# A change to a kernel

A Trainium2 kernel in Tile. Each change is traced through the code before it is run; then its result is given, and at the end why.

## The inputs

From the reference program:

~~~python
kernel_name = 'mk_seq_postln_d2_jaxref_r8_f2ff04'
~~~

The reference program's inputs, by name, type and shape:

~~~text
L0_attn_x: float32 [2, 1024, 128]
L0_attn_Wq: float32 [128, 128]
L0_attn_bq: float32 [128]
L0_attn_Wk: float32 [128, 128]
L0_attn_bk: float32 [128]
L0_attn_Wv: float32 [128, 1024]
L0_attn_bv: float32 [1024]
L0_attn_gamma: float32 [128]
L0_attn_beta: float32 [128]
L0_ffn_w1_w: float32 [512, 128]
L0_ffn_w1_s: float32 [512]
L0_ffn_w2_w: float32 [512, 128]
L0_ffn_w2_s: float32 [512]
L0_ffn_h1_w: float32 [512, 512]
L0_ffn_h1_s: float32 [512]
L0_ffn_h2_w: float32 [512, 512]
L0_ffn_h2_s: float32 [512]
L0_ffn_w3_w: float32 [128, 512]
L0_ffn_w3_s: float32 [128]
L1_attn_Wq: float32 [128, 128]
L1_attn_Wk: float32 [128, 128]
L1_attn_Wv: float32 [128, 128]
L1_attn_conv_q: float32 [128, 4]
L1_attn_conv_k: float32 [128, 4]
L1_attn_conv_v: float32 [128, 4]
L1_attn_Wb: float32 [128, 4]
L1_attn_fir_short: float32 [4, 32, 3]
L1_attn_fir_long: float32 [4, 32, 31]
L1_attn_Wg: float32 [128, 4]
L1_attn_bg: float32 [4]
L1_attn_Wl: float32 [128, 12]
L1_attn_bl: float32 [12]
L1_attn_log_temp: float32 [4]
L1_attn_rms_w: float32 [32]
L1_attn_Wo: float32 [128, 128]
L1_ffn_k0: bool [256, 512]
L1_ffn_k1: bool [512, 512]
L1_ffn_k2: bool [512, 128]
L1_ffn_s0: float32 []
L1_ffn_s1: float32 []
L1_ffn_s2: float32 []
~~~

## The kernel

This version passes the check below. Parts that the changes do not touch are left out, as marked.

~~~python
from contextlib import ExitStack
import concourse.bass as bass
import concourse.tile as tile
from concourse import mybir
from concourse._compat import with_exitstack
F32 = mybir.dt.float32
F32R = mybir.dt.float32r
U8 = mybir.dt.uint8
AF = mybir.ActivationFunctionType
ALU = mybir.AluOpType
AX = mybir.AxisListType
MARK = None
PPB, LEAD, OFF, S1, S2 = 6, 16, 2, 3, 2
ATT_US = 0.01
XJ = {"0": 2, "l": 1, "1": 2}
PLAN = [
    [("0", 0), ("0", 1), ("0", 2), ("1", 0), ("1", 2)],
    [("l", 0), ("l", 2)],
    [("0", 3), ("1", 1), ("1", 3)],
    [("l", 1), ("l", 3)],
]
GROUPS = [(0, 0), (0, 1), (1, 0), (1, 1)]
C_GAMMA, C_BETA, C_BQK = 0, 1, 2
C_W1S, C_W2S, C_H1S, C_H2S, C_W3S = 4, 8, 12, 16, 20
C_CQ, C_CK, C_CV, C_FS, C_RMS, C_LT, C_GB, C_S0, C_S1, C_S2, C_M16, C_EV, C_OD = 21, 25, 29, 33, 36, 37, 38, 39, 40, 41, 42, 43, 44
NSMALL = 45
M_LQ, M_LK, M_LV, M_LG, M_ID, M_QK0, M_QK1, M_WO = range(8)
@with_exitstack
def body(ctx: ExitStack, tc: tile.TileContext, A, out, dbg=None):
    nc = tc.nc
    PS = bass.MemoryType.PSUM
    def mark(label):
        if MARK:
            MARK(nc, label)
    def pool(name, bufs=1, space=None, stack=ctx, **kw):
        if space is not None:
            kw["space"] = space
        return stack.enter_context(tc.tile_pool(name=name, bufs=bufs, **kw))
    const = pool("const")
    dram = pool("dram", 1, bass.MemoryType.DRAM)
    sm = pool("sm", 2)
    keep = pool("keep", 2)
    class Work:
        turn = 0
    def ffn_bufs(nm, banks, stack, wb=3, **kw):
        F = Work()
        F.nm = "f" + nm
        F.wb = wb
        F.ps = [pool(f"psf{nm}", banks, PS, stack, **kw)]
        F.big = pool(f"big{nm}", 1, None, stack, **kw)
        return F
    def l1_bufs(nm, banks, stack, tb=4, **kw):
        L = Work()
        L.nm = "l" + nm
        L.tb = tb
        L.ps = [pool(f"psl{nm}", banks, PS, stack, **kw)]
        L.p = pool(f"l1p{nm}", 1, None, stack, **kw)
        L.kqi = None
        return L
    def kqi(L):
        L.kqi = L.p.tile([128, 16, 96], F32, tag="kqi", name=f"kqi{nm}")
        nc.gpsimd.tensor_copy(L.kqi[:, :, 64:96], masks[:, 32:64].unsqueeze(1).to_broadcast([128, 16, 32]))
    def bcast(ap, n):
        return ap.unsqueeze(len(ap.shape)).to_broadcast(list(ap.shape) + [n])
    def bank(F, shape):
        F.turn += 1
        return F.ps[F.turn % len(F.ps)].tile(shape, F32, tag="ps", name="ps")
    small = const.tile([128, NSMALL], F32, name="small")
    mats = const.tile([128, 5, 128], F32, name="mats")
    masks = const.tile([128, 96], F32, name="masks")
    ident = mats[:, M_ID, :]
    mhalf = const.tile([128, 16], F32, name="mhalf")
    nc.gpsimd.memset(mhalf, -0.5)
    wg = const.tile([128, 3, 128], F32, name="wg")
    bqk = const.tile([128, 2], F32, name="bqk")
    biasv = const.tile([128, 128], F32, name="biasv")
    wo = const.tile([128, 128], F32, name="wo")
    w1h = const.tile([128, 4], F32, name="w1h")
    w12 = const.tile([128, 4], F32, name="w12")
    cvh = const.tile([128, 12], F32, name="cvh")
    gsc = const.tile([128, 2], F32, name="gsc")
    s2x = const.tile([128, 2], F32, name="s2x")
    eye16 = const.tile([128, 16, 16], F32, name="eye16")
    wd = dram.tile([14, 128, 2, 4, 128], F32R, name="wd")
    def sc(i, n=1):
        return small[:, i:i + n]
    FA = ffn_bufs("a", 1, ctx)
    LA = l1_bufs("a", 1, ctx, 3)
    actx = ctx.enter_context(ExitStack())
    AT = Work()
    AT.nm = "at"
    AT.ps = [pool("ps1", S1, PS, actx)]
    ps2 = pool("ps2", S2, PS, actx)
    psv = pool("psv", 1, PS, actx)
    xp = pool("xp", 1, None, actx)
    stk = pool("stk", 1, None, actx)
    pp = pool("pp", PPB, None, actx)
    qk_stacks, vas = [], []
    def pin(ins):
        return tc.keep_in_program_order(ins)
    def prep_stacks(g):
        q = stk.tile([128, 1024], F32R, name=f"q{g}")
        ks = [stk.tile([128, 1024], F32R, name=f"k{g}{e}") for e in range(2)]
        for e in range(2):
            nc.gpsimd.memset(ks[e][96 * e:98, :].bitcast(F32), float(e))
            nc.gpsimd.memset(ks[e][96 - 96 * e:97, :].bitcast(F32), 1.0 - e)
        qk_stacks.append((q, ks))
    def prep_vas():
        for g in range(2):
            va = stk.tile([128, 8, 4, 32], F32, name=f"va{g}")
            nc.gpsimd.memset(va, 0.0)
            nc.gpsimd.memset(va[:, :, :, 16:17], 1.0)
            vas.append(va)
    wtmp = FA.big.tile([128, 3, 128], F32, tag="act", name="wtmp")
    def prep_qk():
        mark("prep")
        nc.gpsimd.tensor_scalar(wg[:, 0:2, :], wtmp[:, 0:2, :], sc(C_GAMMA), 0.0, ALU.mult, ALU.add)
        pb = bank(AT, [128, 2])
        nc.tensor.matmul(pb[:, 0:1], wtmp[:, 0, :], sc(C_BETA), start=True, stop=True)
        nc.tensor.matmul(pb[:, 1:2], wtmp[:, 1, :], sc(C_BETA), start=True, stop=True)
        nc.vector.tensor_tensor(bqk, pb, sc(C_BQK, 2), ALU.add)
    def prep_v():
        mark("prep")
        wv = FA.big.tile([128, 1024], F32, tag="ahi", name="wv")
        nc.sync.dma_start(out=wv, in_=A["wv"])
        bv = FA.big.tile([1, 1024], F32, tag="alo", name="bv")
        nc.sync.dma_start(out=bv, in_=A["bv"])
        nc.sync.dma_start(out=masks, in_=A["masks"])
        wv8 = sm.tile([128, 128], F32, name="wv8", bufs=1)
        nc.vector.tensor_reduce(wv8, wv.rearrange("p (c i) -> p c i", i=8), AX.X, ALU.add)
        bv8 = sm.tile([1, 128], F32, name="bv8", bufs=1)
        nc.vector.tensor_reduce(bv8, bv.rearrange("p (c i) -> p c i", i=8), AX.X, ALU.add)
        nc.gpsimd.tensor_scalar(wg[:, 2, :], wv8, sc(C_GAMMA), 0.0, ALU.mult, ALU.add)
        betar = sm.tile([128, 128], F32, name="betar", bufs=1)
        nc.gpsimd.tensor_copy(betar, sc(C_BETA).to_broadcast([128, 128]))
        ones1 = sm.tile([1, 128], F32, name="ones1", bufs=1)
# ... lines 137 to 139 left out
    def prep_bv(betar, wv8, ones1, bv8):
        mark("prep")
        pb2 = bank(AT, [128, 128])
        nc.tensor.matmul(pb2, betar, wv8, start=True, stop=False)
        nc.tensor.matmul(pb2, ones1, bv8, start=False, stop=True)
        nc.scalar.copy(biasv, pb2)
    def prep_rest():
        mark("weights")
        for c in range(11):
            raw = FA.big.tile([128, 512], F32, tag="u", name="raw", bufs=2)
            nc.sync.dma_start(out=raw, in_=A["wf"][c])
            w = FA.big.tile([128, 2, 4, 128], F32R, tag="w", name="w", bufs=FA.wb)
# ... lines 152 to 162 left out
        ku4 = FA.big.tile([128, 7, 128], mybir.dt.uint32, tag="act", name="ku4")
        nc.sync.dma_start(out=ku4, in_=A["kb"])
        ku = ku4.bitcast(U8)
        for c in range(3):
            w = FA.big.tile([128, 2, 4, 128], F32R, tag="w", name="w", bufs=FA.wb)
            for i in range(2):
# ... lines 169 to 172 left out
                else:
                    ka = FA.big.tile([128, 4, 128], F32, tag="th", name="ka")
                    nc.gpsimd.tensor_scalar(ka, ku[:, 0, :].rearrange("p (k n) -> p k n", k=4), 2.0, 0.0, ALU.mult, ALU.add)
                    kb = FA.big.tile([128, 4, 128], F32, tag="u", name="kb", bufs=2)
                    nc.gpsimd.tensor_scalar(kb, src, -2.0, 0.0, ALU.mult, ALU.add)
                    nc.gpsimd.tensor_tensor(w[:, i], ka, kb, ALU.add)
            nc.sync.dma_start(out=wd[11 + c].bitcast(F32), in_=w.bitcast(F32))
    def ln_stats(F, y, nt):
        st = sm.tile([128, nt, 6], F32, tag=f"st{F.nm}{nt}", name="st")
        mv = sm.tile([128, nt, 2], F32, tag=f"mv{F.nm}{nt}", name="mv")
        for i in range(nt):
            i1 = nc.vector.bn_stats(st[:, i, :], y[:, i, :])
            if F is AT:
                pin(i1)
        for i in range(nt):
            nc.vector.bn_aggr(mv[:, i, :], st[:, i, :])
        r = sm.tile([128, 3, nt], F32, tag=f"r{F.nm}{nt}", name="r")
        nc.gpsimd.tensor_scalar(r[:, 1, :], mv[:, :, 1], 1e-5, None, ALU.add)
        nc.gpsimd.tensor_tensor(r[:, 1, :], r[:, 1, :], mhalf[:, :nt], ALU.pow)
        nc.gpsimd.tensor_scalar(r[:, 0, :], mv[:, :, 0], -1.0, None, ALU.mult)
        return r
    def ln(F, y, o, nt, both=False):
        r = ln_stats(F, y, nt)
        if both:
            nc.gpsimd.tensor_tensor(r[:, 2, :], r[:, 0, :], r[:, 1, :], ALU.mult)
        for i in range(nt):
            if both and i % 2:
                nc.scalar.activation(o[:, i, :], y[:, i, :], AF.Identity, scale=r[:, 1, i:i + 1], bias=r[:, 2, i:i + 1])
            else:
                i1 = nc.gpsimd.tensor_scalar(o[:, i, :], y[:, i, :], r[:, 0, i:i + 1], r[:, 1, i:i + 1], ALU.add, ALU.mult)
                if both:
                    anchors["pool"] = i1
    def to_feat(F, src):
        p = bank(F, [128, 512])
        for i in range(4):
            nc.tensor.transpose(p[:, i * 128:(i + 1) * 128], src[:, i, :], ident)
        return p
    xhTs, hls = {}, {}
    anchors = {}
    def norm_in(b):
        mark(f"norm_in:{b}")
        xt = xp.tile([128, 8, 128], F32, tag="xt", name="xt")
# ... lines 215 to 221 left out
        if b == 0:
            pin(nc.sync.dma_start(out=mats[:, 0:M_ID, :], in_=A["mats"][:, 0:M_ID, :]))
        xhT = xp.tile([128, 1024], F32, tag="xhT", name="xhT")
        xhTs[b] = xhT
        for i in range(2):
            xi = xt[:, 4 * i:4 * i + 4, :]
            ln(AT, xi, xi, 4, b == 0)
        yield
        mark(f"norm_in:{b}")
        for i in range(2):
            p = to_feat(AT, xt[:, 4 * i:4 * i + 4, :])
            nc.scalar.copy(xhT[:, i * 512:(i + 1) * 512], p)
    def proj(gi):
        b, hg = GROUPS[gi]
        mark(f"stacks:{b}{hg}")
        xhT = xhTs[b]
        hi = xp.tile([128, 1024], F32R, tag="hi", name="hi")
        lo = xp.tile([128, 1024], F32R, tag="lo", name="lo")
# ... lines 240 to 248 left out
    def values(gi):
        b, hg = GROUPS[gi]
        mark(f"stacks:{b}{hg}")
        va = vas[gi % 2]
        p = bank(AT, [128, 8, 64])
        for t in range(8):
            nc.tensor.matmul(p[:, t, :], xhTs[b][:, t * 128:(t + 1) * 128], wg[:, 2, 64 * hg:64 * hg + 64], start=True, stop=True)
        nc.vector.tensor_tensor(va[:, :, :, 0:16], p.rearrange("p t (h d) -> p t h d", d=16),
                                biasv[:, 64 * hg:64 * hg + 64].rearrange("p (h d) -> p h d", d=16).unsqueeze(1).to_broadcast([128, 8, 4, 16]), ALU.add)
    def stacks(u):
        gi, pr = u // 2, u % 2
# ... lines 260 to 272 left out
    def pass1(u):
        q, ks = qk_stacks[u % 3]
        mp = sm.tile([128, 2, 8, 2], F32, tag="mp", name="mp")
# ... lines 276 to 284 left out
        m2 = sm.tile([128, 16], F32, tag="m2", name="m2")
# ... lines 286 to 288 left out
        mr = sm.tile([16, 128], F32R, tag="mr", name="mr")
# ... lines 290 to 293 left out
    def pass2(u):
        gi, pr = u // 2, u % 2
# ... lines 296 to 298 left out
        pv = psv.tile([128, 512], F32, tag="pv", name="pv")
        pend = None
        for t in range(9):
            now = []
            if t < 8:
                for i in range(2):
                    for e in range(2):
                        mark(f"pass2:{u}")
                        s2 = ps2.tile([128, 512], F32, tag="s2", name="s2")
                        nc.tensor.matmul(s2, ks[e][0:98, t * 128:(t + 1) * 128], q[0:98, i * 512:(i + 1) * 512], start=True, stop=True)
                        p = pp.tile([128, 512], F32, tag="p", name="p")
# ... lines 310 to 322 left out
        pvs = xp.tile([128, 512], F32, tag="pvs", name="pvs", bufs=2)
        nc.scalar.copy(pvs, pv)
        post_attn(u, pvs)
    def post_attn(u, pvs):
        gi, pr = u // 2, u % 2
        b, hg = GROUPS[gi]
        mark(f"post:{b}{hg}")
        if pr == 0:
            xs[gi] = keep.tile([128, 4, 128], F32, name=f"x{gi}")
            nc.sync.dma_start(out=xs[gi], in_=A["x"][b, 512 * hg:512 * hg + 512, :].rearrange("(h u) d -> u h d", u=128))
        x1 = xs[gi][:, 2 * pr:2 * pr + 2, :]
        y = xp.tile([128, 2, 128], F32, tag="y", name="y", bufs=2)
# ... lines 335 to 338 left out
        rec = sm.tile([128, 4, 2, 2], F32, tag="rec", name="rec")
# ... lines 340 to 344 left out
    def mm3(p, whi, wlo, ahi, alo, nk):
        for k in range(nk):
            n = 0
            for w, a in ((whi, ahi), (wlo, ahi), (whi, alo)):
                nc.tensor.matmul(p, w(k), a(k), start=(k == 0 and n == 0), stop=(k == nk - 1 and n == 2))
                n += 1
    def wload(F, c):
        w = F.big.tile([128, 2, 4, 128], F32R, tag="w", name="w", bufs=F.wb)
        nc.sync.dma_start(out=w.bitcast(F32), in_=wd[c].bitcast(F32))
        return w
    def t512(F, tag, dt=F32, bufs=1):
        return F.big.tile([128, 512], dt, tag=tag, name=tag, bufs=bufs)
    def t2048(F, tag, dt=F32):
        return F.big.tile([128, 4, 512], dt, tag=tag, name=tag)
    def lo_part(m, lo, src, hi):
        (nc.gpsimd, nc.vector)[m % 2].tensor_tensor(lo, src, hi.bitcast(F32), ALU.subtract)
    def ffn0(F, gi):
        x1 = xs[gi]
        mark("ffn0")
        px = to_feat(F, x1)
        xhl = t2048(F, "act", F32R)
        xhi, xlo = xhl[:, 0, :], xhl[:, 1, :]
        nc.scalar.copy(xhi, px)
        nc.vector.tensor_tensor(xlo, px, xhi.bitcast(F32), ALU.subtract)
        hi, lo = t2048(F, "ahi", F32R), t2048(F, "alo", F32R)
        w1, w2 = wload(F, 0), wload(F, 1)
        for m in range(4):
            pa = bank(F, [128, 512])
            mm3(pa, lambda k: w1[:, 0, m, :], lambda k: w1[:, 1, m, :], lambda k: xhi, lambda k: xlo, 1)
            th = t512(F, "th")
            nc.scalar.activation(th, pa, AF.Tanh, scale=w1h[:, m:m + 1])
            u = t512(F, "u", bufs=2)
            nc.vector.scalar_tensor_tensor(u, th, 1.0, pa, ALU.add, ALU.mult)
            pb_ = bank(F, [128, 512])
            mm3(pb_, lambda k: w2[:, 0, m, :], lambda k: w2[:, 1, m, :], lambda k: xhi, lambda k: xlo, 1)
            nc.vector.scalar_tensor_tensor(u, pb_, w12[:, m:m + 1], u, ALU.mult, ALU.mult)
            nc.scalar.copy(hi[:, m, :], u)
            nc.gpsimd.tensor_tensor(lo[:, m, :], u, hi[:, m, :].bitcast(F32), ALU.subtract)
            yield 2.5
            mark("ffn0")
        for c0, cs in ((2, C_H1S), (6, C_H2S)):
            z, nhi, nlo = t2048(F, "act"), t2048(F, "ahi", F32R), t2048(F, "alo", F32R)
            for m in range(4):
                w = wload(F, c0 + m)
                p = bank(F, [128, 512])
                mm3(p, lambda k: w[:, 0, k, :], lambda k: w[:, 1, k, :], lambda k: hi[:, k, :], lambda k: lo[:, k, :], 4)
                nc.scalar.activation(z[:, m, :], p, AF.Identity, scale=sc(cs + m))
                yield 3.5
                mark("ffn0")
            nc.scalar.activation(z, z, AF.Gelu)
            for m in range(4):
                nc.scalar.copy(nhi[:, m, :], z[:, m, :])
                lo_part(m, nlo[:, m, :], z[:, m, :], nhi[:, m, :])
            hi, lo = nhi, nlo
            yield 5.0
            mark("ffn0")
        w = wload(F, 10)
        p = bank(F, [128, 512])
        mm3(p, lambda k: w[:, 0, k, :], lambda k: w[:, 1, k, :], lambda k: hi[:, k, :], lambda k: lo[:, k, :], 4)
        back(F, p, sc(C_W3S), x1)
        yield 8.0
    def back(F, p, scale, res):
        o = t512(F, "th")
        nc.scalar.activation(o, p, AF.Identity, scale=scale)
        q = bank(F, [128, 4, 128])
        for i in range(4):
            nc.tensor.transpose(q[:, i, :], o[:, i * 128:(i + 1) * 128], ident)
        resln(F, t512(F, "u", bufs=2), q, res)
    def resln(F, y, q, res):
        y = y.rearrange("p (h d) -> p h d", d=128)
        nc.vector.tensor_tensor(y, q, res, ALU.add)
        ln(F, y, res, 4)
    prev = {}
    def order(i1, i0):
        tc.add_manual_dep(i1.ins, i0.ins.name,
                          mybir.DependencyInfo(mybir.DependencyClass.NoSync, mybir.DependencyReason.DATA), reason="psum group")
    def diag(p, lhsT, rhs):
        r = []
        for h in range(4):
            hs = slice(32 * h, 32 * h + 32)
            r.append(nc.tensor.matmul(p(hs), lhsT(hs), rhs(hs), start=True, stop=True, tile_position=(32 * h, 32 * h)))
        return r
    def flat(ap):
        return ap.rearrange("p n g -> p (n g)")
    def l1_attn(L, gi):
        b, hg = GROUPS[gi]
        x2 = xs[gi]
        first = hg == 0
        pb = prev.get(b)
        new = {}
        if L.kqi is None:
            kqi(L)
        kq = L.kqi
        def tmp(name, shape=(128, 512)):
            return L.p.tile(list(shape), F32, tag="tmp", name=name, bufs=L.tb)
        def own(tag, shape, bufs=1):
            return L.p.tile(list(shape), F32, tag=tag, name=tag, bufs=bufs)
        def own_sm(shape, tag):
            return sm.tile(shape, F32, tag=L.nm + tag, name=tag)
        def halo(tag, shape):
            return keep.tile(list(shape), F32, name=f"{tag}{gi}")
        def m(label):
            mark(f"{label}:{b}{hg}")
        C3 = (128, 16, 32)
        m("l1prep")
        px = to_feat(L, x2)
        xT = own("xT", (128, 512))
        nc.scalar.copy(xT, px)
        h3 = halo("h3", (128, 3, 3))
        def conv(w, mi):
            p = bank(L, [128, 512])
            nc.tensor.matmul(p, mats[:, mi, :], xT, start=True, stop=True)
            pj = own("pj", (128, 515), 2)
            if first:
                nc.gpsimd.memset(pj[:, 0:3], 0.0)
            else:
                nc.gpsimd.tensor_copy(pj[:, 0:3], pb["pj"][:, w, :])
            nc.scalar.copy(pj[:, 3:515], p)
            a = tmp("cv")
            nc.vector.tensor_scalar(a, p, cvh[:, 4 * w + 3:4 * w + 4], None, ALU.mult)
            for t in range(3):
                nc.vector.scalar_tensor_tensor(a, pj[:, t:t + 512], cvh[:, 4 * w + t:4 * w + t + 1], a, ALU.mult, ALU.add)
            th = tmp("th")
            nc.scalar.activation(th, a, AF.Tanh)
            nc.gpsimd.tensor_copy(h3[:, w, :], pj[:, 512:515])
            return th, a
        def norm(src, n):
            sq = tmp("sq", C3)
            nc.scalar.activation(sq, src, AF.Square)
            ss = own_sm([128, 16], f"ss{n}")
            nc.vector.tensor_reduce(ss, sq, AX.X, ALU.add)
            nc.gpsimd.tensor_scalar(ss, ss, 1e-6, None, ALU.add)
            nc.gpsimd.tensor_tensor(ss, ss, mhalf, ALU.pow)
            return ss
# ... lines 479 to 484 left out
        ak = own("ak", (128, 16, 64))
        kh = ak[:, :, 32:64]
# ... lines 487 to 493 left out
        nc.scalar.activation(zg, p, AF.Identity, scale=gsc[:, 0:1], bias=gsc[:, 1:2])
        gC = tmp("gC", C3)
        nc.vector.transpose(flat(gC), zg)
        gt = own_sm([128, 16, 2], "gt")
        nc.scalar.activation(gt, gC[:, :, 0:2], AF.Tanh, scale=0.5)
        bet = own_sm([128, 16], "bet")
        nbet = own_sm([128, 16], "nbet")
        wgl = own_sm([128, 16], "wgl")
        wlo_ = own_sm([128, 16], "wlo")
        nc.gpsimd.tensor_scalar(bet, gt[:, :, 0], 0.5, 0.5, ALU.mult, ALU.add)
        nc.gpsimd.tensor_scalar(nbet, gt[:, :, 0], -0.5, -0.5, ALU.mult, ALU.add)
        nc.gpsimd.tensor_scalar(wgl, gt[:, :, 1], 0.5, 0.5, ALU.mult, ALU.add)
        nc.gpsimd.tensor_scalar(wlo_, gt[:, :, 1], -0.5, 0.5, ALU.mult, ALU.add)
        gm = own_sm([128, 16], "gm")
        nc.vector.tensor_reduce(gm, gC[:, :, 2:5], AX.X, ALU.max)
        ge = own_sm([128, 16, 3], "ge")
        nc.vector.tensor_tensor(ge, gC[:, :, 2:5], bcast(gm, 3), ALU.subtract)
        nc.scalar.activation(ge, ge, AF.Exp)
        gs = own_sm([128, 16], "gs")
        nc.vector.tensor_reduce(gs, ge, AX.X, ALU.add)
        nc.vector.reciprocal(gs, gs)
        nc.vector.tensor_tensor(gs, gs, wlo_, ALU.mult)
        nc.vector.tensor_tensor(ge, ge, bcast(gs, 3), ALU.mult)
        yield 5.0
        m("l1prep")
        th, a = conv(0, M_LQ)
        qT = kq[:, :, 32:64]
        nc.vector.scalar_tensor_tensor(qT, th.rearrange("p (n c) -> p n c", c=32), 1.0, a.rearrange("p (n c) -> p n c", c=32), ALU.add, ALU.mult)
        yield 5.0
        m("l1gram")
        an = own("an", C3)
# ... lines 525 to 539 left out
        nm = own("nm", (128, 16, 16))
        nc.gpsimd.tensor_copy(nm, eye16)
        pr = own("pr", (128, 16, 16))
        for k in range(15):
            o = pr[:, 0:15 - k, 0:k + 1]
            nc.vector.tensor_tensor(o, bcast(am[:, k, k + 1:16], k + 1), nm[:, k:k + 1, 0:k + 1].to_broadcast([128, 15 - k, k + 1]), ALU.mult)
            nc.vector.tensor_tensor(nm[:, k + 1:16, 0:k + 1], nm[:, k + 1:16, 0:k + 1], o, ALU.add)
            if k % 5 == 4:
                yield 4.0
                m("l1inv")
        nB = own("nB", C3)
        tt = own("tt", C3)
        for src, dst in ((nm, tt), (nm.rearrange("p i k -> p k i"), nB)):
            xn = tmp("xn", C3)
            nc.gpsimd.tensor_scalar(xn[:, :, 0:16], src, sc(C_EV), 0.0, ALU.mult, ALU.add)
            nc.gpsimd.tensor_scalar(xn[:, :, 16:32], src, sc(C_OD), 0.0, ALU.mult, ALU.add)
            nc.vector.transpose(flat(dst).rearrange("p (b e) -> p e b", e=16), xn)
        yield 4.0
        m("l1v")
        th, a = conv(2, M_LV)
        vT = own("v", (128, 514))
        if first:
            nc.gpsimd.memset(vT[:, 0:2], 0.0)
# ... lines 563 to 567 left out
        vC = own("vC", (128, 17, 32))
        if first:
            nc.gpsimd.memset(vC[:, 0, :], 0.0)
        else:
            nc.gpsimd.tensor_copy(vC[:, 0, :], pb["vC"])
        nc.vector.transpose(flat(vC[:, 1:17, :]), vT[:, 2:514])
        hvC = halo("hvC", (128, 32))
        nc.gpsimd.tensor_copy(hvC, vC[:, 16, :])
        kv = own("kv", (128, 16, 64))
        nc.gpsimd.tensor_tensor(kv[:, :, 0:32], kh, bcast(bet, 32), ALU.mult)
        nc.gpsimd.tensor_tensor(kv[:, :, 32:64], vC[:, 1:17, :], bcast(bet, 32), ALU.mult)
        yield 5.0
        m("l1T")
        p = bank(L, [128, 16, 16])
        for n in range(16):
            diag(lambda s: p[s, n, :], lambda s: an[s, n, :], lambda s: tt[s, n, 16:32])
        vv = own("am", (128, 16, 16))
        nc.scalar.activation(vv, p, AF.Identity, scale=sc(C_M16))
        p = bank(L, [128, 16, 16])
        for n in range(16):
            diag(lambda s: p[s, n, :], lambda s: nB[s, n, :], lambda s: vv[s, n, :])
# ... lines 589 to 591 left out
        wu = own("wu", (128, 16, 64))
        for i in range(2):
            p = bank(L, [128, 8, 64])
            for n in range(8):
                diag(lambda s: p[s, n, :], lambda s: tt[s, 8 * i + n, :], lambda s: kv[s, 8 * i + n, :])
            nc.scalar.copy(wu[:, 8 * i:8 * i + 8, :], p)
        yield 5.0
        m("l1wu")
        qm = own("kv", (128, 16, 64))
        for i in range(2):
            p = bank(L, [128, 8, 64])
            for n in range(8):
                diag(lambda s: p[s, n, :], lambda s: wu[s, 8 * i + n, 0:32], lambda s: ak[s, 8 * i + n, :])
            nc.vector.tensor_tensor(qm[:, 8 * i:8 * i + 8, :], kq[:, 8 * i:8 * i + 8, 32:96], p, ALU.subtract)
        p = bank(L, [128, 16, 32])
        for n in range(16):
            diag(lambda s: p[s, n, :], lambda s: kh[s, n, :], lambda s: wu[s, n, 32:64])
        bb = own("an", C3)
        nc.scalar.copy(bb, p)
        yield 5.0
        m("l1scan")
        sa = own("tt", (128, 17, 32))
        if first:
            nc.gpsimd.memset(sa[:, 0, :], 0.0)
        else:
            nc.gpsimd.tensor_copy(sa[:, 0, :], pb["S"])
        for n in range(16):
            p = bank(L, [128, 32])
            diag(lambda s: p[s, :], lambda s: qm[s, n, 32:64], lambda s: sa[s, n, :])
            nc.vector.tensor_tensor(sa[:, n + 1, :], p, bb[:, n, :], ALU.add)
            if n % 4 == 3:
                yield 3.5
                m("l1scan")
        hS = halo("hS", (128, 32))
        nc.gpsimd.tensor_copy(hS, sa[:, 16, :])
        m("l1fir")
        fs = tmp("fs")
        nc.gpsimd.tensor_scalar(fs, vT[:, 2:514], sc(C_FS + 2), 0.0, ALU.mult, ALU.add)
        for t in range(2):
            f1 = tmp("f1")
            nc.gpsimd.tensor_scalar(f1, vT[:, t:t + 512], sc(C_FS + t), 0.0, ALU.mult, ALU.add)
            nc.gpsimd.tensor_tensor(fs, fs, f1, ALU.add)
        fsC = tmp("fsC", C3)
        nc.vector.transpose(flat(fsC), fs)
        pf = bank(L, [128, 32, 16])
        for hp in range(2):
            v2 = own("pj", (128, 16, 32), 2)
            for e in range(2):
                h = 2 * hp + e
                for j in range(2):
                    nc.sync.dma_start(out=v2[64 * e + 32 * j:64 * e + 32 * j + 32], in_=vC[32 * h:32 * h + 32, j:j + 16, :])
            for d in range(32):
                if d % 16 == 0:
                    toep = own(("xT", "nB")[d // 16], C3)
                    nc.sync.dma_start(out=toep, in_=A["toep"][hp, :, d:d + 16, :])
                for e in range(2):
                    h = 2 * hp + e
                    nc.tensor.matmul(pf[32 * h:32 * h + 32, d, :], toep[64 * e:64 * e + 64, d % 16, :], v2[64 * e:64 * e + 64, :, d],
                                     start=True, stop=True, tile_position=(64 * e, 32 * h))
        lC = tmp("lC", C3)
        nc.vector.tensor_tensor(lC, pf.rearrange("p d n -> p n d"), bcast(ge[:, :, 2], 32), ALU.mult)
        nc.gpsimd.tensor_tensor(fsC, fsC, bcast(ge[:, :, 1], 32), ALU.mult)
        nc.gpsimd.tensor_tensor(lC, lC, fsC, ALU.add)
        v0 = tmp("v0", C3)
        nc.gpsimd.tensor_tensor(v0, vC[:, 1:17, :], bcast(ge[:, :, 0], 32), ALU.mult)
        nc.gpsimd.tensor_tensor(lC, lC, v0, ALU.add)
        qC = tmp("qC", C3)
        nc.vector.transpose(qC, qT)
        rq = norm(qC, "q")
        nc.gpsimd.tensor_tensor(wgl, wgl, rq, ALU.mult)
        m("l1out")
        p = bank(L, [128, 16, 32])
        firsts = [None] * 4
        for n in range(16):
            for h in range(4):
                s = slice(32 * h, 32 * h + 32)
                i1 = nc.tensor.matmul(p[s, n, :], ak[s, n, 0:32], wu[s, n, 32:64], start=(n == 0), stop=False,
                                      tile_position=(32 * h, 32 * h), skip_group_check=True)
                if n == 0:
                    firsts[h] = i1
                else:
                    order(i1, firsts[h])
        for n in range(16):
            for h in range(4):
                s = slice(32 * h, 32 * h + 32)
                nc.tensor.matmul(p[s, n, :], qm[s, n, 0:32], sa[s, n, :], start=False, stop=True,
                                 tile_position=(32 * h, 32 * h), skip_group_check=True)
        oC = tmp("oC", C3)
        nc.vector.tensor_tensor(oC, p, bcast(wgl, 32), ALU.mult)
        nc.vector.tensor_tensor(oC, oC, lC, ALU.add)
        yield 5.0
        m("l1rms")
        sq = tmp("sq", C3)
        nc.scalar.activation(sq, oC, AF.Square)
        rs = own_sm([128, 16], "rs")
        nc.vector.tensor_reduce(rs, sq, AX.X, ALU.add)
        nc.gpsimd.tensor_scalar(rs, rs, 1.0 / 32, 1e-5, ALU.mult, ALU.add)
        nc.gpsimd.tensor_tensor(rs, rs, mhalf, ALU.pow)
        nc.vector.tensor_tensor(oC, oC, bcast(rs, 32), ALU.mult)
        oT = tmp("oT")
        nc.vector.transpose(oT, flat(oC))
        q = bank(L, [128, 4, 128])
        for i in range(4):
            nc.tensor.matmul(q[:, i, :], oT[:, i * 128:(i + 1) * 128], wo, start=True, stop=True)
        resln(L, tmp("y"), q, x2)
        prev[b] = {"pj": h3, "v": hv, "vC": hvC, "S": hS}
        yield 8.0
    def mm2(p, w, ahi, alo, nk):
        for k in range(nk):
            nc.tensor.matmul(p, w(k), ahi(k), start=(k == 0), stop=False)
            nc.tensor.matmul(p, w(k), alo(k), start=False, stop=(k == nk - 1))
    def ffn1(F, gi):
        b, hg = GROUPS[gi]
        x3 = xs[gi]
        mark(f"ffn1:{b}{hg}")
        px = to_feat(F, x3)
        xhl = t2048(F, "act", F32R)
        xhi, xlo = xhl[:, 0, :], xhl[:, 1, :]
        nc.scalar.activation(xhi, px, AF.Identity, scale=sc(C_S0))
        nc.vector.scalar_tensor_tensor(xlo, px, sc(C_S0), xhi.bitcast(F32), ALU.mult, ALU.subtract)
        hi, lo = t2048(F, "ahi", F32R), t2048(F, "alo", F32R)
        ws = [wload(F, 11)]
        for m in range(4):
            p = bank(F, [128, 512])
            mm2(p, lambda k: ws[0][:, 0, m, :], lambda k: xhi, lambda k: xlo, 1)
            nc.scalar.activation(hi[:, m, :], p, AF.Relu)
            nc.vector.scalar_tensor_tensor(lo[:, m, :], p, 0.0, hi[:, m, :].bitcast(F32), ALU.max, ALU.subtract)
            yield 1.2
            mark(f"ffn1:{b}{hg}")
        nhi, nlo, act = t2048(F, "ahi", F32R), t2048(F, "alo", F32R), t2048(F, "act")
        ws += [wload(F, 12), wload(F, 13)]
        for m in range(4):
            w = ws[(m + 1) // 2][:, (m + 1) % 2]
            p = bank(F, [128, 512])
            mm2(p, lambda k: w[:, k, :], lambda k: hi[:, k, :], lambda k: lo[:, k, :], 4)
            nc.scalar.activation(act[:, m, :], p, AF.Relu, scale=s2x[:, 0:1])
            nc.gpsimd.tensor_scalar(nhi[:, m, :], act[:, m, :], 1.0, 0.0, ALU.mult, ALU.add)
            lo_part(m, nlo[:, m, :], act[:, m, :], nhi[:, m, :])
            yield 2.5
            mark(f"ffn1:{b}{hg}")
        p = bank(F, [128, 512])
        w = ws[2][:, 1]
        mm2(p, lambda k: w[:, k, :], lambda k: nhi[:, k, :], lambda k: nlo[:, k, :], 4)
        back(F, p, s2x[:, 1:2], x3)
        nc.sync.dma_start(out=out[b, 512 * hg:512 * hg + 512, :].rearrange("(h u) d -> u h d", u=128), in_=x3)
        yield 8.0
    xs = {}
    NG = len(GROUPS)
    NU = 2 * NG
# ... lines 741 to 774 left out
    def att():
        one = front()
        for n in range(32):
            next(one)
        for n in range(LEAD):
            next(one)
        for u in range(NU):
            for n, _ in enumerate(pass2(u)):
                next(one, None)
                yield ATT_US
            if u % 2:
                ready.add(("a", u // 2))
    def jobs(bufs, todo, extra=None):
        for n, (kind, gi) in enumerate(todo):
            if extra and n == XJ[kind]:
                bufs.ps.append(extra)
            need = {"0": ("a", gi), "l": ("f", gi), "1": ("l", gi)}[kind]
            while need not in ready or (kind == "l" and GROUPS[gi][1] and ("l", gi - 1) not in ready):
                yield None
            yield from {"0": ffn0, "l": l1_attn, "1": ffn1}[kind](bufs, gi)
            if kind in "0l":
                ready.add(({"0": "f", "l": "l"}[kind], gi))
    streams = {"att": att()}
    clock = dict.fromkeys(streams, 0.0)
    while streams:
        nm = min(streams, key=lambda n: clock[n])
        c = next(streams[nm], -1)
        if c == -1:
            del streams[nm]
            if nm == "att":
                actx.close()
                FB = ffn_bufs("b", 2, ctx, 2, reuse_waits="tile")
                LB = l1_bufs("b", 2, ctx, 3, reuse_waits="tile")
                extra = [pool(f"ps{i}", 1, PS, ctx, reuse_waits="tile") for i in range(2)]
                for k, v in (("ffn", jobs(FA, PLAN[0], extra[0])), ("l1", jobs(LA, PLAN[1], extra[1])), ("ffnb", jobs(FB, PLAN[2])), ("l1b", jobs(LB, PLAN[3]))):
                    streams[k] = v
                    clock[k] = clock["att"]
        elif c is None:
            clock[nm] = min([clock[n] for n in streams if n != nm and clock[n] > clock[nm]] or [clock[nm]]) + 0.01
        else:
            clock[nm] += c
def layout(inputs):
# ... lines 817 to 834 left out
    s[:, C_RMS] = np.tile(f["L1_attn_rms_w"], 4)
# ... lines 836 to 855 left out
    mk[:, 0:32] = np.tile(np.triu(np.ones((32, 32), np.float32)), (4, 1))
    mk[:, 32:64] = np.tile(np.eye(32, dtype=np.float32), (4, 1))
    d["masks"] = mk
    d["eye16"] = np.tile(np.eye(16, dtype=np.float32), (128, 1, 1))
# ... lines 860 to 878 left out
def kernel(**inputs):
    import concourse.bacc as _bacc
    from concourse.bass_utils import run_bass_kernel_spmd as _run
    arrays = layout(inputs)
    nc = _bacc.Bacc("TRN2", target_bir_lowering=False, num_devices=1)
    A = {k: nc.dram_tensor(k, a.shape, mybir.dt.from_np(a.dtype), kind="ExternalInput").ap() for k, a in arrays.items()}
    out = nc.dram_tensor("out", (2, 1024, 128), F32, kind="ExternalOutput").ap()
    with tile.TileContext(nc, schedule_with_timeline_sim=True) as tc:
        body(tc, A, out)
    r = _run(nc, [arrays], core_ids=[0])
    return r.results[0]["out"]
~~~

## The check

Each version is built for the chip and then run in the instruction-level simulator with its race detector on. The run must end, and the outputs must be finite and agree with the reference within bounds. A version can fail by a data race, a semaphore race, a deadlock, NaN or inf, wrong values, a read of memory that it has not written, or a refusal by the build. The simulator fills memory that was never written with NaN and refuses most reads of bytes that still belong to an earlier tile. Tile gives a tile its slot at its first write; tiles of one tag take their slots in the order in which the code first writes them, while other ready work may be reordered; a deadlock over slots is found when the kernel is built.

## Change 1, to the kernel above

~~~diff
--- before.py
+++ after.py
@@ -12,6 +12,9 @@
 MARK = None
 PPB, LEAD, OFF, S1, S2 = 6, 16, 2, 3, 2
 ATT_US = 0.01
+TB = 4
+EARLY = {"fa": 2, "la": 1}
+BANKS = (1, 2, 1, 1)
 XJ = {"0": 2, "l": 1, "1": 2}
 PLAN = [
     [("0", 0), ("0", 1), ("0", 2), ("1", 0), ("1", 2)],
@@ -39,7 +42,7 @@
     const = pool("const")
     dram = pool("dram", 1, bass.MemoryType.DRAM)
     sm = pool("sm", 2)
-    keep = pool("keep", 2)
+    keep = pool("keep")
     class Work:
         turn = 0
     def ffn_bufs(nm, banks, stack, wb=3, **kw):
@@ -55,11 +58,7 @@
         L.tb = tb
         L.ps = [pool(f"psl{nm}", banks, PS, stack, **kw)]
         L.p = pool(f"l1p{nm}", 1, None, stack, **kw)
-        L.kqi = None
         return L
-    def kqi(L):
-        L.kqi = L.p.tile([128, 16, 96], F32, tag="kqi", name=f"kqi{nm}")
-        nc.gpsimd.tensor_copy(L.kqi[:, :, 64:96], masks[:, 32:64].unsqueeze(1).to_broadcast([128, 16, 32]))
     def bcast(ap, n):
         return ap.unsqueeze(len(ap.shape)).to_broadcast(list(ap.shape) + [n])
     def bank(F, shape):
@@ -85,7 +84,7 @@
     def sc(i, n=1):
         return small[:, i:i + n]
     FA = ffn_bufs("a", 1, ctx)
-    LA = l1_bufs("a", 1, ctx, 3)
+    LA = l1_bufs("a", 1, ctx, TB)
     actx = ctx.enter_context(ExitStack())
     AT = Work()
     AT.nm = "at"
@@ -177,7 +176,7 @@
                     nc.gpsimd.tensor_scalar(kb, src, -2.0, 0.0, ALU.mult, ALU.add)
                     nc.gpsimd.tensor_tensor(w[:, i], ka, kb, ALU.add)
             nc.sync.dma_start(out=wd[11 + c].bitcast(F32), in_=w.bitcast(F32))
-    def ln_stats(F, y, nt):
+    def ln(F, y, o, nt, eng=None, both=False):
         st = sm.tile([128, nt, 6], F32, tag=f"st{F.nm}{nt}", name="st")
         mv = sm.tile([128, nt, 2], F32, tag=f"mv{F.nm}{nt}", name="mv")
         for i in range(nt):
@@ -186,20 +185,17 @@
                 pin(i1)
         for i in range(nt):
             nc.vector.bn_aggr(mv[:, i, :], st[:, i, :])
-        r = sm.tile([128, 3, nt], F32, tag=f"r{F.nm}{nt}", name="r")
-        nc.gpsimd.tensor_scalar(r[:, 1, :], mv[:, :, 1], 1e-5, None, ALU.add)
-        nc.gpsimd.tensor_tensor(r[:, 1, :], r[:, 1, :], mhalf[:, :nt], ALU.pow)
-        nc.gpsimd.tensor_scalar(r[:, 0, :], mv[:, :, 0], -1.0, None, ALU.mult)
-        return r
-    def ln(F, y, o, nt, both=False):
-        r = ln_stats(F, y, nt)
+        r = sm.tile([128, 2, nt], F32, tag=f"r{F.nm}{nt}", name="r")
+        nc.gpsimd.tensor_scalar(r[:, 0, :], mv[:, :, 1], 1e-5, None, ALU.add)
+        nc.gpsimd.tensor_tensor(r[:, 0, :], r[:, 0, :], mhalf[:, :nt], ALU.pow)
         if both:
-            nc.gpsimd.tensor_tensor(r[:, 2, :], r[:, 0, :], r[:, 1, :], ALU.mult)
+            nc.gpsimd.tensor_tensor(r[:, 1, :], mv[:, :, 0], r[:, 0, :], ALU.mult)
+            nc.gpsimd.tensor_scalar(r[:, 1, :], r[:, 1, :], -1.0, None, ALU.mult)
         for i in range(nt):
             if both and i % 2:
-                nc.scalar.activation(o[:, i, :], y[:, i, :], AF.Identity, scale=r[:, 1, i:i + 1], bias=r[:, 2, i:i + 1])
+                nc.scalar.activation(o[:, i, :], y[:, i, :], AF.Identity, scale=r[:, 0, i:i + 1], bias=r[:, 1, i:i + 1])
             else:
-                i1 = nc.gpsimd.tensor_scalar(o[:, i, :], y[:, i, :], r[:, 0, i:i + 1], r[:, 1, i:i + 1], ALU.add, ALU.mult)
+                i1 = (eng or nc.gpsimd).tensor_scalar(o[:, i, :], y[:, i, :], mv[:, i, 0:1], r[:, 0, i:i + 1], ALU.subtract, ALU.mult)
                 if both:
                     anchors["pool"] = i1
     def to_feat(F, src):
@@ -225,7 +221,7 @@
         xhTs[b] = xhT
         for i in range(2):
             xi = xt[:, 4 * i:4 * i + 4, :]
-            ln(AT, xi, xi, 4, b == 0)
+            ln(AT, xi, xi, 4, None, b == 0)
         yield
         mark(f"norm_in:{b}")
         for i in range(2):
@@ -358,7 +354,7 @@
         return F.big.tile([128, 4, 512], dt, tag=tag, name=tag)
     def lo_part(m, lo, src, hi):
         (nc.gpsimd, nc.vector)[m % 2].tensor_tensor(lo, src, hi.bitcast(F32), ALU.subtract)
-    def ffn0(F, gi):
+    def ffn0(F, gi, late):
         x1 = xs[gi]
         mark("ffn0")
         px = to_feat(F, x1)
@@ -401,19 +397,19 @@
         w = wload(F, 10)
         p = bank(F, [128, 512])
         mm3(p, lambda k: w[:, 0, k, :], lambda k: w[:, 1, k, :], lambda k: hi[:, k, :], lambda k: lo[:, k, :], 4)
-        back(F, p, sc(C_W3S), x1)
+        back(F, p, sc(C_W3S), x1, late)
         yield 8.0
-    def back(F, p, scale, res):
+    def back(F, p, scale, res, late):
         o = t512(F, "th")
         nc.scalar.activation(o, p, AF.Identity, scale=scale)
         q = bank(F, [128, 4, 128])
         for i in range(4):
             nc.tensor.transpose(q[:, i, :], o[:, i * 128:(i + 1) * 128], ident)
-        resln(F, t512(F, "u", bufs=2), q, res)
-    def resln(F, y, q, res):
+        resln(F, t512(F, "u", bufs=2), q, res, late)
+    def resln(F, y, q, res, late):
         y = y.rearrange("p (h d) -> p h d", d=128)
         nc.vector.tensor_tensor(y, q, res, ALU.add)
-        ln(F, y, res, 4)
+        ln(F, y, res, 4, nc.vector if late else nc.gpsimd)
     prev = {}
     def order(i1, i0):
         tc.add_manual_dep(i1.ins, i0.ins.name,
@@ -426,15 +422,12 @@
         return r
     def flat(ap):
         return ap.rearrange("p n g -> p (n g)")
-    def l1_attn(L, gi):
+    def l1_attn(L, gi, late):
         b, hg = GROUPS[gi]
         x2 = xs[gi]
         first = hg == 0
         pb = prev.get(b)
-        new = {}
-        if L.kqi is None:
-            kqi(L)
-        kq = L.kqi
+        side = nc.vector if late else nc.gpsimd
         def tmp(name, shape=(128, 512)):
             return L.p.tile(list(shape), F32, tag="tmp", name=name, bufs=L.tb)
         def own(tag, shape, bufs=1):
@@ -446,6 +439,7 @@
         def m(label):
             mark(f"{label}:{b}{hg}")
         C3 = (128, 16, 32)
+        kq = own("kq", (128, 16, 64))
         m("l1prep")
         px = to_feat(L, x2)
         xT = own("xT", (128, 512))
@@ -461,7 +455,10 @@
                 nc.gpsimd.tensor_copy(pj[:, 0:3], pb["pj"][:, w, :])
             nc.scalar.copy(pj[:, 3:515], p)
             a = tmp("cv")
-            nc.vector.tensor_scalar(a, p, cvh[:, 4 * w + 3:4 * w + 4], None, ALU.mult)
+            if late:
+                nc.scalar.activation(a, p, AF.Identity, scale=cvh[:, 4 * w + 3:4 * w + 4])
+            else:
+                nc.vector.tensor_scalar(a, p, cvh[:, 4 * w + 3:4 * w + 4], None, ALU.mult)
             for t in range(3):
                 nc.vector.scalar_tensor_tensor(a, pj[:, t:t + 512], cvh[:, 4 * w + t:4 * w + t + 1], a, ALU.mult, ALU.add)
             th = tmp("th")
@@ -500,20 +497,20 @@
         nbet = own_sm([128, 16], "nbet")
         wgl = own_sm([128, 16], "wgl")
         wlo_ = own_sm([128, 16], "wlo")
+        nc.gpsimd.tensor_scalar(nbet, gt[:, :, 0], -0.5, -0.5, ALU.mult, ALU.add)
         nc.gpsimd.tensor_scalar(bet, gt[:, :, 0], 0.5, 0.5, ALU.mult, ALU.add)
-        nc.gpsimd.tensor_scalar(nbet, gt[:, :, 0], -0.5, -0.5, ALU.mult, ALU.add)
         nc.gpsimd.tensor_scalar(wgl, gt[:, :, 1], 0.5, 0.5, ALU.mult, ALU.add)
         nc.gpsimd.tensor_scalar(wlo_, gt[:, :, 1], -0.5, 0.5, ALU.mult, ALU.add)
         gm = own_sm([128, 16], "gm")
         nc.vector.tensor_reduce(gm, gC[:, :, 2:5], AX.X, ALU.max)
         ge = own_sm([128, 16, 3], "ge")
-        nc.vector.tensor_tensor(ge, gC[:, :, 2:5], bcast(gm, 3), ALU.subtract)
+        nc.gpsimd.tensor_tensor(ge, gC[:, :, 2:5], bcast(gm, 3), ALU.subtract)
         nc.scalar.activation(ge, ge, AF.Exp)
         gs = own_sm([128, 16], "gs")
         nc.vector.tensor_reduce(gs, ge, AX.X, ALU.add)
         nc.vector.reciprocal(gs, gs)
-        nc.vector.tensor_tensor(gs, gs, wlo_, ALU.mult)
-        nc.vector.tensor_tensor(ge, ge, bcast(gs, 3), ALU.mult)
+        nc.gpsimd.tensor_tensor(gs, gs, wlo_, ALU.mult)
+        nc.gpsimd.tensor_tensor(ge, ge, bcast(gs, 3), ALU.mult)
         yield 5.0
         m("l1prep")
         th, a = conv(0, M_LQ)
@@ -549,10 +546,10 @@
                 m("l1inv")
         nB = own("nB", C3)
         tt = own("tt", C3)
-        for src, dst in ((nm, tt), (nm.rearrange("p i k -> p k i"), nB)):
+        for e, src, dst in ((side, nm, tt), (nc.gpsimd, nm.rearrange("p i k -> p k i"), nB)):
             xn = tmp("xn", C3)
-            nc.gpsimd.tensor_scalar(xn[:, :, 0:16], src, sc(C_EV), 0.0, ALU.mult, ALU.add)
-            nc.gpsimd.tensor_scalar(xn[:, :, 16:32], src, sc(C_OD), 0.0, ALU.mult, ALU.add)
+            e.tensor_scalar(xn[:, :, 0:16], src, sc(C_EV), 0.0, ALU.mult, ALU.add)
+            e.tensor_scalar(xn[:, :, 16:32], src, sc(C_OD), 0.0, ALU.mult, ALU.add)
             nc.vector.transpose(flat(dst).rearrange("p (b e) -> p e b", e=16), xn)
         yield 4.0
         m("l1v")
@@ -575,8 +572,53 @@
         nc.gpsimd.tensor_copy(hvC, vC[:, 16, :])
         kv = own("kv", (128, 16, 64))
         nc.gpsimd.tensor_tensor(kv[:, :, 0:32], kh, bcast(bet, 32), ALU.mult)
-        nc.gpsimd.tensor_tensor(kv[:, :, 32:64], vC[:, 1:17, :], bcast(bet, 32), ALU.mult)
+        side.tensor_tensor(kv[:, :, 32:64], vC[:, 1:17, :], bcast(bet, 32), ALU.mult)
         yield 5.0
+        def fir():
+            m("l1fir")
+            fs = tmp("fs")
+            nc.gpsimd.tensor_scalar(fs, vT[:, 2:514], sc(C_FS + 2), 0.0, ALU.mult, ALU.add)
+            for t in range(2):
+                if late:
+                    nc.vector.scalar_tensor_tensor(fs, vT[:, t:t + 512], sc(C_FS + t), fs, ALU.mult, ALU.add)
+                else:
+                    f1 = tmp("f1")
+                    nc.gpsimd.tensor_scalar(f1, vT[:, t:t + 512], sc(C_FS + t), 0.0, ALU.mult, ALU.add)
+                    nc.gpsimd.tensor_tensor(fs, fs, f1, ALU.add)
+            fsC = tmp("fsC", C3)
+            nc.vector.transpose(flat(fsC), fs)
+            pf = bank(L, [128, 32, 16])
+            for hp in range(2):
+                v2 = own("pj", C3, 2)
+                for e in range(2):
+                    h = 2 * hp + e
+                    for j in range(2):
+                        nc.sync.dma_start(out=v2[64 * e + 32 * j:64 * e + 32 * j + 32], in_=vC[32 * h:32 * h + 32, j:j + 16, :])
+                for d in range(32):
+                    if d % 8 == 0:
+                        toep = own(("nm", "pr")[d // 8 % 2], (128, 8, 32))
+                        nc.sync.dma_start(out=toep, in_=A["toep"][hp, :, d:d + 8, :])
+                    for e in range(2):
+                        h = 2 * hp + e
+                        nc.tensor.matmul(pf[32 * h:32 * h + 32, d, :], toep[64 * e:64 * e + 64, d % 8, :], v2[64 * e:64 * e + 64, :, d],
+                                         start=True, stop=True, tile_position=(64 * e, 32 * h))
+                yield 4.0
+                m("l1fir")
+            nc.gpsimd.tensor_tensor(fsC, fsC, bcast(ge[:, :, 1], 32), ALU.mult)
+            lC = own("xT", C3)
+            nc.vector.tensor_tensor(lC, pf.rearrange("p d n -> p n d"), bcast(ge[:, :, 2], 32), ALU.mult)
+            side.tensor_tensor(lC, lC, fsC, ALU.add)
+            v0 = tmp("v0", C3)
+            nc.gpsimd.tensor_tensor(v0, vC[:, 1:17, :], bcast(ge[:, :, 0], 32), ALU.mult)
+            side.tensor_tensor(lC, lC, v0, ALU.add)
+            qC = tmp("qC", C3)
+            nc.vector.transpose(qC, qT)
+            rq = norm(qC, "q")
+            nc.gpsimd.tensor_tensor(wgl, wgl, rq, ALU.mult)
+            yield 5.0
+            return lC
+        if late:
+            lC = yield from fir()
         m("l1T")
         p = bank(L, [128, 16, 16])
         for n in range(16):
@@ -597,18 +639,36 @@
             nc.scalar.copy(wu[:, 8 * i:8 * i + 8, :], p)
         yield 5.0
         m("l1wu")
+        p = bank(L, [128, 16, 32])
+        for n in range(16):
+            diag(lambda s: p[s, n, :], lambda s: kh[s, n, :], lambda s: wu[s, n, 32:64])
+        bb = own("an", C3)
+        nc.scalar.copy(bb, p)
         qm = own("kv", (128, 16, 64))
         for i in range(2):
             p = bank(L, [128, 8, 64])
             for n in range(8):
                 diag(lambda s: p[s, n, :], lambda s: wu[s, 8 * i + n, 0:32], lambda s: ak[s, 8 * i + n, :])
-            nc.vector.tensor_tensor(qm[:, 8 * i:8 * i + 8, :], kq[:, 8 * i:8 * i + 8, 32:96], p, ALU.subtract)
-        p = bank(L, [128, 16, 32])
-        for n in range(16):
-            diag(lambda s: p[s, n, :], lambda s: kh[s, n, :], lambda s: wu[s, n, 32:64])
-        bb = own("an", C3)
-        nc.scalar.copy(bb, p)
+            cs = slice(8 * i, 8 * i + 8)
+            nc.vector.tensor_tensor(qm[:, cs, 32:64], masks[:, 32:64].unsqueeze(1).to_broadcast([128, 8, 32]), p[:, :, 32:64], ALU.subtract)
+            nc.vector.tensor_tensor(qm[:, cs, 0:32], kq[:, cs, 32:64], p[:, :, 0:32], ALU.subtract)
         yield 5.0
+        def attn_u():
+            m("l1out")
+            po = bank(L, [128, 16, 32])
+            firsts = [None] * 4
+            for n in range(16):
+                for h in range(4):
+                    s = slice(32 * h, 32 * h + 32)
+                    i1 = nc.tensor.matmul(po[s, n, :], ak[s, n, 0:32], wu[s, n, 32:64], start=(n == 0), stop=False,
+                                          tile_position=(32 * h, 32 * h), skip_group_check=True)
+                    if n == 0:
+                        firsts[h] = i1
+                    else:
+                        order(i1, firsts[h])
+            return po
+        if late:
+            po = attn_u()
         m("l1scan")
         sa = own("tt", (128, 17, 32))
         if first:
@@ -624,60 +684,17 @@
                 m("l1scan")
         hS = halo("hS", (128, 32))
         nc.gpsimd.tensor_copy(hS, sa[:, 16, :])
-        m("l1fir")
-        fs = tmp("fs")
-        nc.gpsimd.tensor_scalar(fs, vT[:, 2:514], sc(C_FS + 2), 0.0, ALU.mult, ALU.add)
-        for t in range(2):
-            f1 = tmp("f1")
-            nc.gpsimd.tensor_scalar(f1, vT[:, t:t + 512], sc(C_FS + t), 0.0, ALU.mult, ALU.add)
-            nc.gpsimd.tensor_tensor(fs, fs, f1, ALU.add)
-        fsC = tmp("fsC", C3)
-        nc.vector.transpose(flat(fsC), fs)
-        pf = bank(L, [128, 32, 16])
-        for hp in range(2):
-            v2 = own("pj", (128, 16, 32), 2)
-            for e in range(2):
-                h = 2 * hp + e
-                for j in range(2):
-                    nc.sync.dma_start(out=v2[64 * e + 32 * j:64 * e + 32 * j + 32], in_=vC[32 * h:32 * h + 32, j:j + 16, :])
-            for d in range(32):
-                if d % 16 == 0:
-                    toep = own(("xT", "nB")[d // 16], C3)
-                    nc.sync.dma_start(out=toep, in_=A["toep"][hp, :, d:d + 16, :])
-                for e in range(2):
-                    h = 2 * hp + e
-                    nc.tensor.matmul(pf[32 * h:32 * h + 32, d, :], toep[64 * e:64 * e + 64, d % 16, :], v2[64 * e:64 * e + 64, :, d],
-                                     start=True, stop=True, tile_position=(64 * e, 32 * h))
-        lC = tmp("lC", C3)
-        nc.vector.tensor_tensor(lC, pf.rearrange("p d n -> p n d"), bcast(ge[:, :, 2], 32), ALU.mult)
-        nc.gpsimd.tensor_tensor(fsC, fsC, bcast(ge[:, :, 1], 32), ALU.mult)
-        nc.gpsimd.tensor_tensor(lC, lC, fsC, ALU.add)
-        v0 = tmp("v0", C3)
-        nc.gpsimd.tensor_tensor(v0, vC[:, 1:17, :], bcast(ge[:, :, 0], 32), ALU.mult)
-        nc.gpsimd.tensor_tensor(lC, lC, v0, ALU.add)
-        qC = tmp("qC", C3)
-        nc.vector.transpose(qC, qT)
-        rq = norm(qC, "q")
-        nc.gpsimd.tensor_tensor(wgl, wgl, rq, ALU.mult)
+        if not late:
+            lC = yield from fir()
+            po = attn_u()
         m("l1out")
-        p = bank(L, [128, 16, 32])
-        firsts = [None] * 4
         for n in range(16):
             for h in range(4):
                 s = slice(32 * h, 32 * h + 32)
-                i1 = nc.tensor.matmul(p[s, n, :], ak[s, n, 0:32], wu[s, n, 32:64], start=(n == 0), stop=False,
-                                      tile_position=(32 * h, 32 * h), skip_group_check=True)
-                if n == 0:
-                    firsts[h] = i1
-                else:
-                    order(i1, firsts[h])
-        for n in range(16):
-            for h in range(4):
-                s = slice(32 * h, 32 * h + 32)
-                nc.tensor.matmul(p[s, n, :], qm[s, n, 0:32], sa[s, n, :], start=False, stop=True,
+                nc.tensor.matmul(po[s, n, :], qm[s, n, 0:32], sa[s, n, :], start=False, stop=True,
                                  tile_position=(32 * h, 32 * h), skip_group_check=True)
         oC = tmp("oC", C3)
-        nc.vector.tensor_tensor(oC, p, bcast(wgl, 32), ALU.mult)
+        nc.vector.tensor_tensor(oC, po, bcast(wgl, 32), ALU.mult)
         nc.vector.tensor_tensor(oC, oC, lC, ALU.add)
         yield 5.0
         m("l1rms")
@@ -693,14 +710,14 @@
         q = bank(L, [128, 4, 128])
         for i in range(4):
             nc.tensor.matmul(q[:, i, :], oT[:, i * 128:(i + 1) * 128], wo, start=True, stop=True)
-        resln(L, tmp("y"), q, x2)
+        resln(L, tmp("y"), q, x2, late)
         prev[b] = {"pj": h3, "v": hv, "vC": hvC, "S": hS}
         yield 8.0
     def mm2(p, w, ahi, alo, nk):
         for k in range(nk):
             nc.tensor.matmul(p, w(k), ahi(k), start=(k == 0), stop=False)
             nc.tensor.matmul(p, w(k), alo(k), start=False, stop=(k == nk - 1))
-    def ffn1(F, gi):
+    def ffn1(F, gi, late):
         b, hg = GROUPS[gi]
         x3 = xs[gi]
         mark(f"ffn1:{b}{hg}")
@@ -732,7 +749,7 @@
         p = bank(F, [128, 512])
         w = ws[2][:, 1]
         mm2(p, lambda k: w[:, k, :], lambda k: nhi[:, k, :], lambda k: nlo[:, k, :], 4)
-        back(F, p, s2x[:, 1:2], x3)
+        back(F, p, s2x[:, 1:2], x3, late)
         nc.sync.dma_start(out=out[b, 512 * hg:512 * hg + 512, :].rearrange("(h u) d -> u h d", u=128), in_=x3)
         yield 8.0
     xs = {}
@@ -787,11 +804,11 @@
     def jobs(bufs, todo, extra=None):
         for n, (kind, gi) in enumerate(todo):
             if extra and n == XJ[kind]:
-                bufs.ps.append(extra)
+                bufs.ps += extra
             need = {"0": ("a", gi), "l": ("f", gi), "1": ("l", gi)}[kind]
             while need not in ready or (kind == "l" and GROUPS[gi][1] and ("l", gi - 1) not in ready):
                 yield None
-            yield from {"0": ffn0, "l": l1_attn, "1": ffn1}[kind](bufs, gi)
+            yield from {"0": ffn0, "l": l1_attn, "1": ffn1}[kind](bufs, gi, n >= EARLY.get(bufs.nm, 0))
             if kind in "0l":
                 ready.add(({"0": "f", "l": "l"}[kind], gi))
     streams = {"att": att()}
@@ -803,9 +820,9 @@
             del streams[nm]
             if nm == "att":
                 actx.close()
-                FB = ffn_bufs("b", 2, ctx, 2, reuse_waits="tile")
-                LB = l1_bufs("b", 2, ctx, 3, reuse_waits="tile")
-                extra = [pool(f"ps{i}", 1, PS, ctx, reuse_waits="tile") for i in range(2)]
+                FB = ffn_bufs("b", BANKS[0], ctx, 2, reuse_waits="tile")
+                LB = l1_bufs("b", BANKS[1], ctx, TB, reuse_waits="tile")
+                extra = [[pool(f"ps{F.nm}{i}", 1, PS, ctx, reuse_waits="tile") for i in range(n)] for F, n in ((FA, BANKS[2]), (LA, BANKS[3]))]
                 for k, v in (("ffn", jobs(FA, PLAN[0], extra[0])), ("l1", jobs(LA, PLAN[1], extra[1])), ("ffnb", jobs(FB, PLAN[2])), ("l1b", jobs(LB, PLAN[3]))):
                     streams[k] = v
                     clock[k] = clock["att"]
~~~

### Trace

1. The hunks in order.
- Constants `TB = 4`, `EARLY = {"fa": 2, "la": 1}`, `BANKS = (1, 2, 1, 1)`.
- `keep` drops from 2 buffers to 1; `kqi` and its 96-wide tile go; `LA` gets `TB` tmp buffers instead of 3.
- `ln` absorbs `ln_stats`; `r` shrinks to `[128, 2, nt]`; an engine argument appears.
- `ffn0`, `back`, `resln`, `l1_attn`, `ffn1` take `late`.
- `kq` becomes a per-call `(128, 16, 64)` tile of tag "kq".
- `conv` may scale on ScalarE; `bet`/`nbet` swap; three gate operations move to GpSimd; `xn` and `kv` use `side`.
- The FIR becomes generator `fir()`, early when late; `toep` uses tags "nm"/"pr", `lC` tag "xT".
- `bb` is computed before `qm`; the identity is read from `masks`.
- `attn_u()` opens `po`, before the scan when late.
- `bufs.ps += extra`; FB gets 1 bank, LB 2, and FA and LA one extra pool each.

2. `keep` at one buffer: do tiles alias? The names are `x{gi}`, `h3{gi}`, `hS{gi}` and so on, each created once per gi. The one-buffer `stk` pool likewise holds `q{g}` and `k{g}{e}` under distinct names, all live together. Each name owns its slot, and every halo is written once, so nothing is evicted.

3. `ln`: with `both`, `r[:, 1]` is `mv0 * r0`, then times -1, so the activation computes `y*rstd - mean*rstd`. Otherwise `(y - mean) * rstd` is formed. The scalars `mv[:, i, 0:1]` and `r[:, 0, i:i + 1]` are both fp32, which meets the Vector engine's same-dtype condition. The arithmetic is unchanged.

4. `kq` loses columns 64:96. The printed reader was `kq[..., 32:96]`; now `masks[:, 32:64]` minus `p[:, :, 32:64]` fills `qm` 32:64, and `kq[:, cs, 32:64]` minus `p[:, :, 0:32]` fills 0:32. `masks` is loaded in `prep_v`, and each operation has only one PSUM input. Lines 479 to 493 and 525 to 539 are left out; the printed readers stay below column 64.

5. GpSimd moves: `gC`, `gm`, `ge`, `gs`, `wlo_` are all SBUF tiles. No PSUM operand reaches GpSimd: the `p` and `pf` consumers stay on `nc.vector` or `nc.scalar`. The late `conv` reads PSUM on ScalarE with a per-partition scale, which is legal.

6. Are reused tags still live? `toep` is 8*32 = 256 fp32, the same 1024 bytes as `nm` and `pr`, whose printed readers are the inverse loop and the `xn` operations, all earlier than `fir`. `lC` takes "xT" after the last printed matmul on `xT`, in `conv(2, ...)`. `v2` uses two "pj" slots of 515 after the convs read them. Lines 589 to 591 are left out. No printed read follows an overwrite.

7. The tmp tiles in early `fir`: fs, f1, f1, fsC, v0, qC, sq with four slots. v0, qC and sq need the slots of fs and the two f1, read by the transpose and already added. Then oC needs the slot of fsC, v0, qC or sq, whichever is free first. Each release precedes its need, with no cycle.

8. PSUM capacity after `actx.close()`: FA 1, LA 1, FB 1, LB 2, extras 1 + 1, seven of eight banks. FB with one bank: `pa` is consumed by `th` and `u` before `pb_` is written, and in `back` `p` is copied to `o` before `q`. That serializes without a cycle.

9. How long does `po` hold its bank when late? `attn_u` calls `bank(L, ...)`, writes with `start=(n == 0), stop=False`, and `po` is read only by `oC` after the second set of matmuls, which read `sa[s, n, :]` for all n. So it stays live through the whole scan, while the scan calls `p = bank(L, [128, 32])` sixteen times.

10. The LA case, from `PLAN[1] = [("l", 0), ("l", 2)]`. At n = 0, `late` is `0 >= 1`, false; `po` comes after the scan and no `bank` call occurs between it and `oC`, so one bank suffices. At n = 1, `n == XJ["l"]` runs `bufs.ps += extra`, adding `BANKS[3]` = 1 pool, and `late` is `1 >= EARLY["la"]`, true. `LA.ps` is now two pools, each with `bufs=1` and tag "ps".

11. Rotation: `F.turn += 1` then `F.ps[F.turn % len(F.ps)]`, with length 2. Let `po` take turn t, pool t % 2. Scan n = 0 takes t+1, the other pool; its `diag` runs and `sa[:, 1]` is written. Scan n = 1 takes t+2, the same pool as `po`, whose single slot is held.

12. Does anything free `po` first? The matmuls for n = 1 need the slot; `po` is released after `oC` reads it; `oC` needs `qm` times `sa[s, 2, :]` and beyond; `sa[:, 2]` is written by `nc.vector.tensor_tensor(sa[:, n + 1, :], p, bb[:, n, :], ALU.add)` from the n = 1 `p`. The cycle closes: the n = 1 scan matmul waits on `oC`, and `oC` waits on it. Reordering cannot help, since tiles of one tag take their slots in the order in which the code first writes them, so `po` comes first, and the rest are data dependencies plus a one-slot pool; `bank` fixes the pool in Python regardless of what is free. The last trip, n = 15, would meet the same held slot.

13. LB differs. It is always late, but its `ps` list is one pool with two buffers; with slots taken from the free ones, `po` keeps one and the scan recycles the other. A strict rotation there would also block, but the finding does not need it.

14. Accumulation in `po`: the Trainium skill's PSUM page says `first_mm` clears bits for the whole bank and written quadrants. Each quadrant's n = 0 matmul is ordered first by `order`, and the scan's `start=True` matmuls would go to other banks. No fault arises here.

15. Ranking: tags, operands, spaces and accumulation close on the printed lines. The late LA call for gi = 2 holds a one-slot pool across a loop that alternates back to it on the second trip, on every schedule. The forecast is a slot deadlock, found when the kernel is built.

Verdict before the run: it deadlocks (chance of passing: 4 in 100).

### Result

The version deadlocked.

~~~text
DeadlockException: Deadlock detected!
Tile ps_6774 (needed by I-6775, InstMatmult from kernel.py::421) is waiting for a slot of tag 'ps' (without tag= or offset=, a tile's tag is its name) of pool 'psla0' (bufs=1); all of that tag's slots are held by ps_6701.
Tile w_8353 (needed by I-8354, InstDMACopy from kernel.py::349) is waiting for a slot of tag 'w' (without tag= or offset=, a tile's tag is its name) of pool 'bigb' (bufs=2); all of that tag's slots are held by w_8326, w_8351.
If the tiles on a line above must be live at the same time, raise bufs= for their tag or give some of them another tag.
  line 903, in kernel: with tile.TileContext(nc, schedule_with_timeline_sim=True) as tc:
~~~

## Trying a fix

Steps 9 to 12 found it: `ps_6701` is `po`, holding the only slot of `psla0`, and `ps_6774` is the second scan tile. `w_8353` likely follows: `ffn1(3)` waits through group 3 on group 2. The scan can skip `po`'s pool; any added one-slot pool still rotates back.

~~~diff
--- before.py
+++ after.py
@@ -670,4 +670,7 @@
         if late:
             po = attn_u()
+            pools = L.ps
+            if len(pools) > 1:
+                L.ps = [r for n, r in enumerate(pools) if n != L.turn % len(pools)]
         m("l1scan")
         sa = own("tt", (128, 17, 32))
@@ -696,4 +699,6 @@
         oC = tmp("oC", C3)
         nc.vector.tensor_tensor(oC, po, bcast(wgl, 32), ALU.mult)
+        if late:
+            L.ps = pools
         nc.vector.tensor_tensor(oC, oC, lC, ALU.add)
         yield 5.0
~~~

All sixteen scan tiles of the late LA call now use the other one-slot pool, each freed by its `sa` addition. LB keeps its single two-slot pool. The full list returns after `oC` reads `po`, and the total stays at seven banks. The remaining risk is a second fault hidden by the deadlock, in group 3 or in the left-out lines; LB's late call for group 1 is not reported as stuck, which makes that less likely. Chance of passing: 85 in 100.

The patched version passed the check.

The run confirms that the deadlock is gone once the scan leaves the accumulator's pool alone, though the patched version was not run on a chip. The patch cures the fault: `po` still opens before the scan. It gives up the alternation between two banks in LA's late scan. LB is left unpatched and rests on its two slots; with `BANKS[1]` at 1 it would block, since the guard `len(pools) > 1` skips it.

## Why change 1 failed

A tile request fixed to one pool waits for that pool's slot even when another pool is free, so an accumulator whose last read depends on a loop's tiles, and to whose pool the loop's rotation returns while it is live, must lie outside that rotation, or its pool must have another slot free for the loop, as the pool of LB has. The rule comes from `bank`, which picks by the turn counter alone, and from the message. The kernel before the change opened this accumulator only after the scan and took no further bank until `oC` had read it.

On a chip. The build stops while the instructions are being ordered, so no program exists and nothing reaches a chip.

The trace in hindsight. Steps 10 to 12 decided it, and the message confirms the pool, the held tile and the second scan trip.

Step 7 covers only the call that is not late, which makes the two `f1` tiles. The late call makes fs, fsC, v0, qC, sq, so sq waits on fs and oC on one of the others; still no cycle.

Step 2 is false in "every halo is written once": `h3` gets one slice per `conv` call; it is created once, which is what protects it.

Steps 4 and 6 closed partly on left-out lines. Step 4 gives one range too wide: of lines 479 to 493, lines 485 and 486 (`ak` and `kh`) are printed, which changes nothing. The patched version passed with the two-buffer LB pool of step 13 unchanged, so that pool does not block.

To carry over. When an accumulator is opened before a loop that also draws PSUM tiles through a fixed rotation over one-slot pools, follow the turn counter for one full rotation and check whether it returns to the accumulator's pool while it is live.
